# A change to a kernel

A Trainium2 kernel in Tile for eight cores. Each change is traced through the code before it is run; then its result is given, and at the end why.

## The inputs

From the reference program:

~~~python
kernel_name = 'mk_adaln_d1_jaxref_r8_b2aa2c'
~~~

The reference program's inputs, by name, type and shape, before any split over the cores:

~~~text
L0_attn_x: bfloat16 [32, 256, 128]
L0_attn_W_qkv: bfloat16 [3072, 128]
L0_attn_b_qkv: bfloat16 [3072]
L0_attn_W_o: bfloat16 [128, 1024]
L0_attn_b_o: bfloat16 [128]
L0_ffn_gate_weight: bfloat16 [32, 128]
L0_ffn_gate_bias: bfloat16 [32]
L0_ffn_w_gate: bfloat16 [32, 128, 64]
L0_ffn_w_up: bfloat16 [32, 128, 64]
L0_ffn_w_down: bfloat16 [32, 64, 128]
L0_ffn_shared_w_gate: bfloat16 [128, 64]
L0_ffn_shared_w_up: bfloat16 [128, 64]
L0_ffn_shared_w_down: bfloat16 [64, 128]
L0_ffn_anchor_w_gate: bfloat16 [16, 128, 32]
L0_ffn_anchor_w_up: bfloat16 [16, 128, 32]
L0_ffn_anchor_w_down: bfloat16 [16, 32, 128]
L0_c: bfloat16 [32, 128]
L0_wmod: bfloat16 [128, 768]
~~~

## The kernel

This version passes the check below. Lines that stand in the diff are not repeated here, as marked.

~~~python
from contextlib import ExitStack
from concourse import mybir
from concourse.kernels.custom_comms.mesh import tile_mesh_allgather_device
F32 = mybir.dt.float32
BF16 = mybir.dt.bfloat16
ACT = mybir.ActivationFunctionType
ALU = mybir.AluOpType
AX = mybir.AxisListType
NEG = -1.0e30
def input_shard_spec():
    ax = ("core_a", "core_b", "hbm")
    return {"L0_attn_x": (ax, None, None), "L0_c": (ax, None)}
def kernel(tc, ins, outs):
    nc = tc.nc
    x, out = ins["L0_attn_x"], outs[0]
    rg = [list(range(8))]
    V, A, G = nc.vector, nc.scalar, nc.gpsimd
    def mm(o, lhsT, rhs, start, stop):
        nc.tensor.matmul(o, lhsT=lhsT, rhs=rhs, start=start, stop=stop, skip_group_check=True)
    es = ExitStack()
    with es:
        cp = es.enter_context(tc.sbuf_pool(name="const", bufs=1))
        wk = es.enter_context(tc.sbuf_pool(name="work", bufs=2))
        pt = es.enter_context(tc.sbuf_pool(name="pt", bufs=4))
# ... lines 25 to 46 stand in the diff
        nc.sync.dma_start(out=borow[:], in_=ins["L0_attn_b_o"].rearrange("(o e) -> o e", o=1))
        gwn = ct([32, 128], BF16, "gwn")
        nc.sync.dma_start(out=gwn[:], in_=ins["L0_ffn_gate_weight"][:, :])
        gb16 = ct([128, 32], BF16, "gb16")
        nc.sync.dma_start(
# ... lines 52 to 66 stand in the diff
        V.memset(eps2[:], 1.1920929e-07)
        mhalf = ct([128, 4], F32, "mhalf")
        V.memset(mhalf[:], -0.5)
        maskM = ct([128, 4, 128], BF16, "maskM")
        G.memset(maskM[:], 0.0)
        G.affine_select(
            out=maskM[:], in_=maskM[:], pattern=[[0, 4], [1, 128]], compare_op=ALU.is_ge,
            fill=NEG, base=0, channel_multiplier=-1,
        )
        WqT = ct([128, 8, 128], BF16, "WqT")
        WkT = ct([128, 8, 128], BF16, "WkT")
# ... lines 78 to 84 stand in the diff
        bob = ct([1, 4, 128], BF16, "bob")
        dgb = ct([128, 4, 128], BF16, "dgb")
        gwT = ct([128, 32], BF16, "gwT")
        nT = ct([128, 1024], BF16, "nT")
        qes = ExitStack()
        qkp = qes.enter_context(tc.sbuf_pool(name="qkp", bufs=1))
        qT = qkp.tile([128, 8, 1024], BF16, name="qT")
        kT = qkp.tile([128, 8, 1024], BF16, name="kT")
        X1 = ct([128, 8, 128], F32, "X1")
        h2T = ct([128, 1024], BF16, "h2T")
        cwT = ct([48, 1024], BF16, "cwT")
        outS = ct([128, 8, 128], BF16, "outS")
        cwd = nc.dram_tensor("cwd", [48, 1024], BF16)
        wg = ct([128, 42 * 64], BF16, "wg")
# ... lines 99 to 131 stand in the diff
            sgn = ct([128, 2, 4], F32, "sgn")
            V.tensor_scalar(sgn[:], gv, 0.0, 2.0, ALU.is_ge, ALU.mult)
            V.tensor_scalar(sgn[:], sgn[:], -1.0, None, ALU.add)
            V.tensor_tensor(gc[:], gv, sgn[:], ALU.mult)
            V.scalar_tensor_tensor(gc[:], gc[:], 0.25, sgn[:], ALU.max, ALU.mult)
            dga = ct([128, 4, 128], BF16, "dga")
            for b in range(4):
                G.tensor_scalar(dga[:, b], ident[:], gc[:, 0, b:b + 1], 1.0, ALU.mult, ALU.mult)
            yield
            yield
            gp = mtile([128, 4, 128], F32)
            mm(gp[:], ones[:], dga[:], True, True)
            A.copy(gaB[:], gp[:])
            for b in range(4):
                G.tensor_scalar(dgb[:, b], ident[:], gc[:, 1, b:b + 1], 1.0, ALU.mult, ALU.mult)
            tp = mtile([128, 8, 128], BF16)
            for j in range(8):
                nc.tensor.transpose(tp[:, j], Won[:, j * 128:(j + 1) * 128], ident[:])
            woT = ct([128, 8, 128], BF16, "woT")
            A.copy(woT[:], tp[:])
            yield
            for b in range(4):
                G.tensor_tensor(WoTb[:, b], woT[:],
                                gaB[:, b].unsqueeze(1).to_broadcast([128, 8, 128]), ALU.mult)
                G.tensor_tensor(bob[:, b], borow[:], gaB[0:1, b], ALU.mult)
# ... lines 157 to 277 stand in the diff
            vc = (2 * g + par) * 256
            t0 = b * 256
            mm(vp[:], ones[0:1, :], bv[:, vc:vc + 256].unsqueeze(1).to_broadcast([1, 2, 256]), True, False)
            for k in range(2):
                mm(vp[:, k], nT[:, t0 + k * 128:t0 + k * 128 + 128], wvf[:, vc:vc + 256], False, True)
            st_[u]["vp"] = vp
        def vscale(u):
            d = st_[u]
            r = pt.tile([128, 8], F32, name="r")
            V.reciprocal(r[:], d["sm"][:])
            Vs = pt.tile([128, 8, 64], BF16, name="Vs")
            V.tensor_tensor(Vs[:], d["vp"][:].rearrange("p k (i d) -> p (k i) d", d=64),
                            r[:].unsqueeze(2).to_broadcast([128, 8, 64]), ALU.mult)
            d["Vs"] = Vs
        zts = {}
        def zstep(u, ih, eng):
            b, g, _ = units[u]
            if b not in zts:
                zts[b] = wk.tile([128, 8, 256], BF16, name="zT")
            zp = mtile([128, 2, 256], F32)
            for par, uu in ((0, u - 1), (1, u)):
                P = slice(par * 64, par * 64 + 64)
                d = st_[uu]
                for j in range(2):
                    i = 2 * ih + j
                    mm(zp[P, j], d["Vs"][:, i], d["P0"][:, i], j == 0, False)
                    mm(zp[P, j, 128:256], d["Vs"][:, 4 + i], d["P1"][:, i], False, True)
            j0 = 4 * g + 2 * ih
            if eng is A:
                A.copy(zts[b][:, j0:j0 + 2], zp[:])
            else:
                V.tensor_copy(zts[b][:, j0:j0 + 2], zp[:])
        def outproj(b):
            zT = zts[b]
            yp = mtile([128, 2, 128], F32)
            for k in range(2):
# ... lines 314 to 320 stand in the diff
            st = wk.tile([128, 2, 6], F32, name="st2")
            mv = wk.tile([128, 2, 2], F32, name="mv2")
            for k in range(2):
                V.bn_stats(st[:, k], src[:, k])
                V.bn_aggr(mv[:, k], st[:, k])
            rs = wk.tile([128, 2], F32, name="rs2")
            G.tensor_scalar(rs[:], mv[:, :, 1], 1e-5, 1.0, ALU.add, ALU.mult)
            G.tensor_tensor(rs[:], rs[:], mhalf[:, 0:2], ALU.pow)
            xh = wk.tile([128, 2, 128], BF16, name="xh2")
            for k in range(2):
                G.tensor_scalar(xh[:, k], src[:, k], mv[:, k, 0:1], rs[:, k:k + 1],
                                ALU.subtract, ALU.mult)
            yield
# ... lines 334 to 340 stand in the diff
            lp = mtile([128, 4, 32], F32)
            for k in range(4):
                mm(lp[:, k], h2T[:, t0 + k * 128:t0 + (k + 1) * 128], gwT[:], k == 0, True)
            s = wk.tile([128, 4, 32], F32, name="s")
            if hb == 0:
                A.activation(s[:], lp[:], ACT.Exp, scale=-1.0)
                V.tensor_scalar(s[:], s[:], 1.0, None, ALU.add)
                V.reciprocal(s[:], s[:])
            else:
                A.activation(s[:], lp[:], ACT.Tanh, scale=0.5)
                V.tensor_scalar(s[:], s[:], 0.5, 0.5, ALU.mult, ALU.add)
            yield
            scb = wk.tile([128, 4, 4, 8], F32, name="scb")
            scf = scb[:].rearrange("p k a b -> p k (a b)")
            V.tensor_tensor(scf, s[:], gb16[:].unsqueeze(1).to_broadcast([128, 4, 32]), ALU.add)
            m8 = wk.tile([128, 4, 4, 8], F32, name="m8")
            for k in range(4):
                for a in range(4):
                    V.max(m8[:, k, a], scb[:, k, a])
            gs = wk.tile([128, 4, 8], F32, name="gs")
            G.memset(gs[:], NEG)
            V.tensor_tensor(gs[:, :, 0:4], m8[:, :, :, 0], m8[:, :, :, 1], ALU.add)
            gm = wk.tile([128, 4, 8], F32, name="gm")
            for k in range(4):
                V.max(gm[:, k], gs[:, k])
            yield
            pen = wk.tile([128, 4, 4], F32, name="pen")
            V.tensor_tensor(pen[:], gs[:, :, 0:4], gm[:, :, 1:2].to_broadcast([128, 4, 4]), ALU.is_ge)
            V.tensor_scalar(pen[:], pen[:], -1.0, 1.0e30, ALU.add, ALU.mult)
            msk = wk.tile([128, 4, 4, 8], F32, name="msk")
            mskf = msk[:].rearrange("p k a b -> p k (a b)")
            V.tensor_tensor(
                msk[:].rearrange("p k a b -> p (k a) b"), scb[:].rearrange("p k a b -> p (k a) b"),
                pen[:].rearrange("p k a -> p (k a)").unsqueeze(2).to_broadcast([128, 16, 8]), ALU.add)
            t8 = wk.tile([128, 4, 8], F32, name="t8")
            for k in range(4):
                V.max(t8[:, k], mskf[:, k])
            w = wk.tile([128, 4, 32], F32, name="w")
            V.tensor_tensor(w[:], mskf, t8[:, :, 5:6].to_broadcast([128, 4, 32]), ALU.is_ge)
            V.tensor_tensor(w[:], w[:], s[:], ALU.mult)
            ws = wk.tile([128, 4], F32, name="ws")
            V.tensor_reduce(ws[:], w[:], AX.X, ALU.add)
            yield
            V.tensor_scalar(ws[:], ws[:], 1e-20, 5.0, ALU.add, ALU.mult)
            V.reciprocal(ws[:], ws[:])
            cw = wk.tile([128, 4, 48], BF16, name="cw")
            V.tensor_tensor(cw[:, :, 0:32], w[:], ws[:].unsqueeze(2).to_broadcast([128, 4, 32]), ALU.mult)
            oh = wk.tile([128, 4, 16, 2], F32, name="oh")
            V.tensor_tensor(oh[:].rearrange("p k a b -> p k (a b)"), mskf,
                            t8[:, :, 0:1].to_broadcast([128, 4, 32]), ALU.is_ge)
            oh2 = wk.tile([128, 4, 16], F32, name="oh2")
            V.tensor_tensor(oh2[:], oh[:, :, :, 0], oh[:, :, :, 1], ALU.max)
            V.tensor_scalar(cw[:, :, 32:48], oh2[:], 0.1, None, ALU.mult)
            yield
            tp = mtile([48, 4, 128], BF16)
            for k in range(4):
                nc.tensor.transpose(tp[:, k], cw[:, k], ident[:])
            hs = slice(t0, t0 + 512)
# ... lines 399 to 407 stand in the diff
                                  in_=av[e].unsqueeze(0).to_broadcast([32, 4, 512]))
        def moe_weights():
            V.tensor_copy(wg[0:1, 0:1], nT[0:1, 0:1])
            V.tensor_copy(wu[0:1, 0:1], nT[0:1, 0:1])
            V.tensor_copy(wd[0:1, 0:16, 0:1], nT[0:1, 0:16].unsqueeze(2))
            for t, n in ((wg, "gate"), (wu, "up")):
                nc.sync.dma_start(out=t[:, 0:2048].rearrange("h (e i) -> h e i", i=64),
                                  in_=ins["L0_ffn_w_" + n].rearrange("e h i -> h e i"))
                nc.sync.dma_start(out=t[:, 2048:2560].rearrange("h (e i) -> h e i", i=32),
                                  in_=ins["L0_ffn_anchor_w_" + n].rearrange("e h i -> h e i"))
                nc.sync.dma_start(out=t[:, 2560:2624], in_=ins["L0_ffn_shared_w_" + n][:, :])
            nc.sync.dma_start(out=wd[:, 0:16],
                              in_=ins["L0_ffn_w_down"].rearrange("(m e) i h -> (e i) m h", e=2))
# ... lines 421 to 437 stand in the diff
            def add(self, g):
                self.chains.append(g)
            def step(self):
                for g in list(self.chains):
                    try:
                        next(g)
                    except StopIteration:
                        self.chains.remove(g)
            def flush(self):
# ... lines 447 to 493 stand in the diff
            zstep(15, 1, V)
            yield
            yield from outproj(3)
# ... lines 497 to 504 stand in the diff
                c, m = items[i]
                hs = slice(c * 512, c * 512 + 512)
                n = 64 if m == 20 else 128
                g_ = gp.tile([128, 512], F32, name="g_")
                u_ = gp.tile([128, 512], F32, name="u_")
                mm(g_[0:n], wg[:, m * 128:m * 128 + n], h2T[:, hs], True, True)
                mm(u_[0:n], wu[:, m * 128:m * 128 + n], h2T[:, hs], True, True)
                s_ = pt.tile([128, 512], BF16, name="s_")
                A.activation(s_[0:n], g_[0:n], ACT.Silu)
                return g_, u_, s_, n
            def mid(i, fr):
                c, m = items[i]
# ... lines 517 to 528 stand in the diff
                    eng.tensor_tensor(a2[:], a_[:], cwB[:, m, hs], ALU.mult)
                    a_ = a2
                return a_, n
            def back(i, am):
                c, m = items[i]
                a_, n = am
                if m == 20:
                    acc[c] = gp.tile([128, 512], F32, name="op")
                mm(acc[c][:], wd[0:n, m], a_[0:n], m == 20, m == 19)
                if m == 19:
                    fo = wk.tile([128, 512], BF16, name="fo")
# ... lines 540 to 547 stand in the diff
                if i == 20:
                    fill.flush()
                if i < N:
                    fr[i] = front(i)
                if 0 <= i - 1 < N:
                    am[i - 1] = mid(i - 1, fr.pop(i - 1))
                if i < 20:
# ... lines 555 to 564 stand in the diff
~~~

## The check

Each version is built for the chip and then run in the instruction-level simulator with its race detector on. The run must end, and the outputs must be finite and agree with the reference within bounds. A version can fail by a data race, a semaphore race, a deadlock, NaN or inf, wrong values, a read of memory that it has not written, or a refusal by the build. The simulator fills memory that was never written with NaN and refuses most reads of bytes that still belong to an earlier tile. Tile gives a tile its slot at its first write; tiles of one tag take their slots in the order in which the code first writes them, while other ready work may be reordered; a deadlock over slots is found when the kernel is built.

## Change 1, to the kernel above

~~~diff
--- before.py
+++ after.py
@@ -25,22 +25,25 @@
         def ct(shape, dt, name):
             return cp.tile(shape, dt, name=name)
         X = ct([128, 8, 128], BF16, "X")
-        xv = x.rearrange("b (k p) d -> p (b k) d", p=128)
-        nc.sync.dma_start(out=X[:, 0:4], in_=xv[:, 0:4])
+        xv = x.rearrange("b (p k) d -> p b (k d)", k=2)
+        Xv = X[:].rearrange("p (b k) d -> p b (k d)", k=2)
         c4 = ct([4, 128], BF16, "c4")
         nc.scalar.dma_start(out=c4[:], in_=ins["L0_c"][:, :])
+        A.preload_act_table_set("natural_log_exp_and_others")
+        nc.sync.dma_start(out=Xv[:, 0], in_=xv[:, 0])
         wmod = ct([128, 768], BF16, "wmod")
-        nc.scalar.dma_start(out=wmod[:], in_=ins["L0_wmod"][:, :])
+        nc.sync.dma_start(out=wmod[:], in_=ins["L0_wmod"][:, :])
         Wn = ct([128, 8, 384], BF16, "Wn")
         wsrc = ins["L0_attn_W_qkv"].rearrange("(j p c) D -> p j (c D)", p=128, c=3)
-        nc.sync.dma_start(out=Wn[:, 0:4], in_=wsrc[:, 0:4])
+        nc.scalar.dma_start(out=Wn[:, 0:4], in_=wsrc[:, 0:4])
+        nc.sync.dma_start(out=Xv[:, 1], in_=xv[:, 1])
         b8 = ct([8, 384], BF16, "b8")
-        nc.scalar.dma_start(out=b8[:], in_=ins["L0_attn_b_qkv"].rearrange("(j e) -> j e", j=8))
-        nc.scalar.dma_start(out=Wn[:, 4:8], in_=wsrc[:, 4:8])
+        nc.sync.dma_start(out=b8[:], in_=ins["L0_attn_b_qkv"].rearrange("(j e) -> j e", j=8))
+        nc.sync.dma_start(out=Wn[:, 4:8], in_=wsrc[:, 4:8])
         cwB = ct([128, 20, 1024], BF16, "cwB")
         brow = cwB[0:1, 0:3].rearrange("o a b -> o (a b)")
         nc.sync.dma_start(out=brow, in_=ins["L0_attn_b_qkv"].rearrange("(o e) -> o e", o=1))
-        nc.sync.dma_start(out=X[:, 4:8], in_=xv[:, 4:8])
+        nc.sync.dma_start(out=Xv[:, 2:4], in_=xv[:, 2:4])
         Won = ct([128, 1024], BF16, "Won")
         nc.sync.dma_start(out=Won[:], in_=ins["L0_attn_W_o"][:, :])
         borow = ct([1, 128], BF16, "borow")
@@ -52,15 +55,14 @@
             out=gb16[:],
             in_=ins["L0_ffn_gate_bias"].rearrange("(o e) -> o e", o=1).to_broadcast([128, 32]),
         )
-        A.preload_act_table_set("natural_log_exp_and_others")
+        ones = ct([128, 128], BF16, "ones")
+        V.memset(ones[:], 1.0)
         ident = ct([128, 128], BF16, "ident")
         G.memset(ident[:], 1.0)
         G.affine_select(
             out=ident[:], in_=ident[:], pattern=[[1, 128]], compare_op=ALU.is_equal,
             fill=0.0, base=0, channel_multiplier=-1,
         )
-        ones = ct([128, 128], BF16, "ones")
-        V.memset(ones[:], 1.0)
         eps1 = ct([128, 1], F32, "eps1")
         V.memset(eps1[:], 1e-5)
         eps2 = ct([128, 1], F32, "eps2")
@@ -78,7 +80,7 @@
         WvT = ct([128, 8, 128], BF16, "WvT")
         wvf = WvT[:].rearrange("p a b -> p (a b)")
         WoTb = ct([128, 4, 8, 128], BF16, "WoTb")
-        bcol = ct([128, 3, 8], F32, "bcol")
+        bcol = ct([128, 8], BF16, "bcol")
         bv = ct([1, 1024], BF16, "bv")
         mod = ct([128, 6, 4], F32, "mod")
         gaB = ct([128, 4, 128], BF16, "gaB")
@@ -99,33 +101,37 @@
         wu = ct([128, 42 * 64], BF16, "wu")
         wd = ct([128, 21, 128], BF16, "wd")
         mps = es.enter_context(tc.psum_pool(name="mps", bufs=2))
+        mcur = [mps]
+        es2 = ExitStack()
         def mtile(shape, dt, name="m"):
-            return mps.tile(shape, dt, name=name, tag="m")
+            return mcur[0].tile(shape, dt, name=name, tag="m")
         def rsqrt_act(o, i, scale, eps):
             A.activation(o, i, ACT.Ln, bias=eps, scale=scale)
             A.activation(o, o, ACT.Exp, scale=-0.5)
         scT = ct([128, 2, 4], BF16, "scT")
-        def modulation():
-            sg = wk.tile([4, 128], F32, name="sg")
-            A.activation(sg[:], c4[:], ACT.Exp, scale=-1.0)
+        def warm(n):
+            ps = mtile([128, 4, 128], F32, name="warm")
+            for _ in range(n):
+                mm(ps[:], ones[:], ones[:].unsqueeze(1).to_broadcast([128, 4, 128]), True, True)
+        def mod_a():
+            cps = mtile([128, 4], BF16)
+            nc.tensor.transpose(cps[:], c4[:], ident[0:4, 0:4])
+            sg = wk.tile([128, 4], F32, name="sg")
+            A.activation(sg[:], cps[:], ACT.Exp, scale=-1.0)
             V.tensor_scalar(sg[:], sg[:], 1.0, None, ALU.add)
             V.reciprocal(sg[:], sg[:])
-            scf = wk.tile([4, 128], F32, name="scf")
-            V.tensor_tensor(scf[:], sg[:], c4[:], ALU.mult)
-            sc4 = wk.tile([4, 2, 128], BF16, name="sc4")
-            V.tensor_copy(sc4[:, 0], scf[:])
-            V.tensor_tensor(sc4[:, 1], scf[:], sc4[:, 0], ALU.subtract)
-            scps = mtile([128, 2, 4], BF16)
-            for v in range(2):
-                nc.tensor.transpose(scps[:, v], sc4[:, v], ident[0:4, 0:4])
-            V.tensor_copy(scT[:], scps[:])
+            scf = wk.tile([128, 4], F32, name="scf")
+            V.tensor_tensor(scf[:], sg[:], cps[:], ALU.mult)
+            V.tensor_copy(scT[:, 0], scf[:])
+            V.tensor_tensor(scT[:, 1], scf[:], scT[:, 0], ALU.subtract)
+        def mod_b():
             mp = mtile([128, 6, 4], F32)
             for j in range(6):
                 for v in range(2):
                     mm(mp[:, j], wmod[:, j * 128:(j + 1) * 128], scT[:, v], j == 0 and v == 0, v == 1)
             V.tensor_copy(mod[:], mp[:])
-            V.tensor_scalar(mod[:, 1], mod[:, 1], 1.0, None, ALU.add)
-            V.tensor_scalar(mod[:, 4], mod[:, 4], 1.0, None, ALU.add)
+            cv = mod[:].rearrange("p (a c) b -> p a c b", a=2)[:, :, 1]
+            V.tensor_scalar(cv, cv, 1.0, None, ALU.add)
         def gates():
             gv = mod[:].rearrange("p (a c) b -> p a c b", a=2)[:, :, 2]
             gc = ct([128, 2, 4], F32, "gc")
@@ -157,121 +163,113 @@
             tp = mtile([128, 32], BF16)
             nc.tensor.transpose(tp[:], gwn[:], ident[0:32, 0:32])
             V.tensor_copy(gwT[:], tp[:])
-        def ln1(hb):
-            late = hb == 1
-            src = X[:, 4 * hb:4 * hb + 4]
-            st = wk.tile([128, 4, 6], F32, name="st")
-            mv = wk.tile([128, 4, 2], F32, name="mv")
-            for k in range(4):
-                V.bn_stats(st[:, k], src[:, k])
+        def ln1(b):
+            late = b >= 2
+            st = wk.tile([128, 2, 6], F32, name="st")
+            mv = wk.tile([128, 2, 2], F32, name="mv")
+            for k in range(2):
+                V.bn_stats(st[:, k], X[:, 2 * b + k])
+            for k in range(2):
                 V.bn_aggr(mv[:, k], st[:, k])
-            rs = wk.tile([128, 4], F32, name="rs")
+            rs = wk.tile([128, 2], F32, name="rs")
             rsqrt_act(rs[:], mv[:, :, 1], 1.0, eps1[:])
-            xh = wk.tile([128, 4, 128], BF16, name="xh")
-            for k in range(4):
-                eng = G if late or k == 3 else V
-                eng.tensor_scalar(xh[:, k], src[:, k], mv[:, k, 0:1], rs[:, k:k + 1],
-                                  ALU.subtract, ALU.mult)
+            xh = wk.tile([128, 2, 128], BF16, name="xh")
+            for k in range(2):
+                (G if late else V).tensor_scalar(xh[:, k], X[:, 2 * b + k], mv[:, k, 0:1], rs[:, k:k + 1],
+                                                 ALU.subtract, ALU.mult)
             yield
             if late:
                 yield
+            tp = mtile([128, 2, 128], BF16)
+            for k in range(2):
+                nc.tensor.transpose(tp[:, k], xh[:, k], ident[:])
+            hT = wk.tile([128, 256], BF16, name="hT")
+            hq = wk.tile([128, 256], BF16, name="hq")
+            tpf = tp[:].rearrange("p k t -> p (k t)")
+            sa, ca = mod[:, 0, b:b + 1], mod[:, 1, b:b + 1]
+            A.activation(hq[:], tpf, ACT.Square, bias=sa, scale=ca)
+            V.tensor_scalar(hT[:], tpf, ca, sa, ALU.mult, ALU.add)
+            yield
+            sq = mtile([128, 256], F32)
+            mm(sq[:], ones[:], hq[:], True, True)
+            rr = wk.tile([128, 256], F32, name="rr")
+            rsqrt_act(rr[:], sq[:], 1.0 / 128, eps2[:])
+            (G if late else V).tensor_tensor(
+                nT[:, b * 256:b * 256 + 256].rearrange("f (p k) -> f k p", k=2),
+                hT[:].rearrange("f (k p) -> f k p", k=2), rr[:].rearrange("f (k p) -> f k p", k=2), ALU.mult)
+        def w_prep(c, W, g, eng):
             tp = mtile([128, 4, 128], BF16)
-            for k in range(4):
-                nc.tensor.transpose(tp[:, k], xh[:, k], ident[:])
-            hT = wk.tile([128, 512], BF16, name="hT")
-            hq = wk.tile([128, 512], BF16, name="hq")
-            tpf = tp[:].rearrange("p k t -> p (k t)")
-            for i in range(2):
-                b = 2 * hb + i
-                c = slice(i * 256, i * 256 + 256)
-                sa, ca = mod[:, 0, b:b + 1], mod[:, 1, b:b + 1]
-                V.tensor_scalar(hT[:, c], tpf[:, c], ca, sa, ALU.mult, ALU.add)
-                A.activation(hq[:, c], tpf[:, c], ACT.Square, bias=sa, scale=ca)
-            yield
-            sq = mtile([128, 512], F32)
-            mm(sq[:], ones[:], hq[:], True, True)
-            rr = wk.tile([128, 512], F32, name="rr")
-            rsqrt_act(rr[:], sq[:], 1.0 / 128, eps2[:])
-            (G if late else V).tensor_tensor(nT[:, hb * 512:hb * 512 + 512], hT[:], rr[:], ALU.mult)
-        def wqk_prep(c, W, eng):
-            tp = mtile([128, 8, 128], BF16)
-            for j in range(8):
-                nc.tensor.transpose(tp[:, j], Wn[:, j, c * 128:(c + 1) * 128], ident[:])
+            for j in range(4):
+                nc.tensor.transpose(tp[:, j], Wn[:, 4 * g + j, c * 128:(c + 1) * 128], ident[:])
+            dst = W[:, 4 * g:4 * g + 4]
             if eng is A:
-                A.copy(W[:], tp[:])
-            else:
-                eng.tensor_copy(W[:], tp[:])
+                A.copy(dst, tp[:])
+            else:
+                eng.tensor_copy(dst, tp[:])
         def bias_prep():
-            tp = mtile([128, 3, 8], BF16)
-            b8v = b8[:].rearrange("j (p c) -> j c p", c=3)
-            for c in range(3):
-                nc.tensor.transpose(tp[:, c], b8v[:, c], ident[0:8, 0:8])
+            tp = mtile([128, 8], BF16)
+            nc.tensor.transpose(tp[:], b8[:].rearrange("j (p c) -> j c p", c=3)[:, 1], ident[0:8, 0:8])
             V.tensor_copy(bcol[:], tp[:])
-        def wv_prep():
-            tp = mtile([128, 8, 128], BF16)
-            for j in range(8):
-                nc.tensor.transpose(tp[:, j], Wn[:, j, 256:384], ident[:])
+        def wv_prep(g):
+            tp = mtile([128, 4, 128], BF16)
+            for j in range(4):
+                nc.tensor.transpose(tp[:, j], Wn[:, 4 * g + j, 256:384], ident[:])
             wv = wvf.rearrange("p (g par j d) -> p g par j d", g=2, par=2, j=4)
-            tv = tp[:].rearrange("p a b -> p (a b)").rearrange(
-                "p (g j par d) -> p g par j d", g=2, par=2, j=4)
-            for g in range(2):
-                V.tensor_copy(wv[:, g], tv[:, g])
+            tv = tp[:].rearrange("p j (par d) -> p par j d", par=2)
+            V.tensor_copy(wv[:, g], tv)
             bsrc = brow.rearrange("o (g j par d c) -> o g c par j d", g=2, j=4, par=2, c=3)
             bdst = bv[:].rearrange("o (g par j d) -> o g par j d", g=2, par=2, j=4)
-            for g in range(2):
-                G.tensor_copy(bdst[:, g], bsrc[:, g, 2])
-        def qk(hb, j, c, eng):
-            tsl = slice(hb * 512, hb * 512 + 512)
+            G.tensor_copy(bdst[:, g], bsrc[:, g, 2])
+        def qk(b, jj, c):
+            tsl = slice(b * 256, b * 256 + 256)
             W, dst = ((WqT, qT), (WkT, kT))[c]
-            ps = mtile([128, 512], F32)
-            mm(ps[:], W[:, j], nT[:, tsl], True, True)
-            if eng is A:
-                A.activation(dst[:, j, tsl], ps[:], ACT.Identity, bias=bcol[:, c, j:j + 1])
-            else:
-                V.tensor_scalar(dst[:, j, tsl], ps[:], bcol[:, c, j:j + 1], None, ALU.add)
+            ps = mtile([128, 2, 256], F32)
+            for i in range(2):
+                mm(ps[:, i], W[:, 2 * jj + i], nT[:, tsl], True, True)
+            d = dst[:, 2 * jj:2 * jj + 2, tsl]
+            if c == 0:
+                A.copy(d, ps[:])
+            else:
+                V.tensor_tensor(d, ps[:], bcol[:, 2 * jj:2 * jj + 2].unsqueeze(2).to_broadcast([128, 2, 256]),
+                                ALU.add)
         units = [(b, g, par) for b in range(4) for g in range(2) for par in range(2)]
         st_ = {}
-        def scores(u, sps):
+        def scores(u, half):
             b, g, par = units[u]
             P = slice(par * 64, par * 64 + 64)
             t0 = b * 256
-            sp = sps.tile([128, 3, 4, 128], F32, name="sp")
-            for bank in (0, 2):
-                mm(sp[:, bank], ident[:], maskM[:], True, False)
-            for i in range(4):
-                pr = 4 * g + i
-                k0 = kT[P, pr, t0:t0 + 128]
-                q0 = qT[P, pr, t0:t0 + 128]
-                q1 = qT[P, pr, t0 + 128:t0 + 256]
-                mm(sp[:, 0, i], k0, q0, False, True)
-                mm(sp[:, 1, i], k0, q1, i == 0, True)
-            for i in range(4):
-                pr = 4 * g + i
-                mm(sp[:, 2, i], kT[P, pr, t0 + 128:t0 + 256], qT[P, pr, t0 + 128:t0 + 256], False, True)
-            st_[u] = dict(sp=sp)
-        def maxes(u):
+            d = st_.setdefault(u, {})
+            if half == 0:
+                sp = d["sA"] = sps.tile([128, 2, 4, 128], F32, name="sA")
+                nm = d["nA"] = pt.tile([128, 4], F32, name="nA")
+                mm(sp[:, 0], ident[:], maskM[:], True, False)
+                for i in range(4):
+                    k0 = kT[P, 4 * g + i, t0:t0 + 128]
+                    mm(sp[:, 0, i], k0, qT[P, 4 * g + i, t0:t0 + 128], False, True)
+                    mm(sp[:, 1, i], k0, qT[P, 4 * g + i, t0 + 128:t0 + 256], i == 0, True)
+                V.tensor_reduce(nm[:], sp[:].rearrange("p a i q -> p i a q"), AX.XY, ALU.max, negate=True)
+            else:
+                sp = d["sB"] = sps.tile([128, 4, 128], F32, name="sB")
+                nm = d["nB"] = pt.tile([128, 4], F32, name="nB")
+                mm(sp[:], ident[:], maskM[:], True, False)
+                for i in range(4):
+                    mm(sp[:, i], kT[P, 4 * g + i, t0 + 128:t0 + 256], qT[P, 4 * g + i, t0 + 128:t0 + 256],
+                       False, True)
+                V.tensor_reduce(nm[:], sp[:], AX.X, ALU.max, negate=True)
+        def exps(u, half):
             d = st_[u]
-            sp = d["sp"]
-            nm = pt.tile([128, 8], F32, name="nm")
-            V.tensor_reduce(nm[:, 0:4], sp[:, 0:2].rearrange("p a i q -> p i a q"), AX.XY, ALU.max,
-                            negate=True)
-            V.tensor_reduce(nm[:, 4:8], sp[:, 2], AX.X, ALU.max, negate=True)
-            d["nm"] = nm
-        def exps(u):
-            d = st_[u]
-            sp, nm = d["sp"], d["nm"]
-            sm = pt.tile([128, 8], F32, name="sm")
-            P0 = pt.tile([128, 4, 256], BF16, name="P0")
-            P1 = pt.tile([128, 4, 128], BF16, name="P1")
-            for i in range(4):
-                A.activation(P0[:, i].rearrange("p (a q) -> p a q", a=2), sp[:, 0:2, i], ACT.Exp,
-                             bias=nm[:, i:i + 1], accum_out=sm[:, i:i + 1])
-            yield
-            for i in range(4):
-                A.activation(P1[:, i], sp[:, 2, i], ACT.Exp, bias=nm[:, 4 + i:5 + i],
-                             accum_out=sm[:, 4 + i:5 + i])
-            d.update(sm=sm, P0=P0, P1=P1)
-            yield
+            if half == 0:
+                sm = d["sm"] = pt.tile([128, 8], F32, name="sm")
+                P0 = d["P0"] = pt.tile([128, 4, 256], BF16, name="P0")
+                for i in range(4):
+                    A.activation(P0[:, i].rearrange("p (a q) -> p a q", a=2), d["sA"][:, 0:2, i], ACT.Exp,
+                                 bias=d["nA"][:, i:i + 1], accum_out=sm[:, i:i + 1])
+            else:
+                sm = d["sm"]
+                P1 = d["P1"] = pt.tile([128, 4, 128], BF16, name="P1")
+                for i in range(4):
+                    A.activation(P1[:, i], d["sB"][:, i], ACT.Exp, bias=d["nB"][:, i:i + 1],
+                                 accum_out=sm[:, 4 + i:5 + i])
         def values(u):
             b, g, par = units[u]
             vp = mtile([128, 2, 256], F32)
@@ -314,7 +312,7 @@
                 mm(yp[:, k], ident[:], X[:, 2 * b + k], k == 0, False)
                 mm(yp[:, k], ones[0:1, :], bob[:, b], False, False)
                 for j in range(8):
-                    mm(yp[:, k], zT[:, j, k * 128:(k + 1) * 128], WoTb[:, b, j], False, j == 7)
+                    mm(yp[:, k], zT[:, j].rearrange("f (p k) -> f k p", k=2)[:, k], WoTb[:, b, j], False, j == 7)
             A.copy(X1[:, 2 * b:2 * b + 2], yp[:])
             yield
             src = X1[:, 2 * b:2 * b + 2]
@@ -334,7 +332,7 @@
             tp = mtile([128, 2, 128], BF16)
             for k in range(2):
                 nc.tensor.transpose(tp[:, k], xh[:, k], ident[:])
-            V.tensor_scalar(h2T[:, b * 256:b * 256 + 256], tp[:].rearrange("p k t -> p (k t)"),
+            V.tensor_scalar(h2T[:, b * 256:b * 256 + 256].rearrange("f (p k) -> f k p", k=2), tp[:],
                             mod[:, 4, b:b + 1], mod[:, 3, b:b + 1], ALU.mult, ALU.add)
         def router(hb):
             t0 = hb * 512
@@ -399,9 +397,10 @@
             V.tensor_copy(cwT[:, hs], tp[:].rearrange("p k t -> p (k t)"))
             nc.sync.dma_start(out=cwd[:, hs], in_=cwT[:, hs])
             ev = cwd[0:32, hs].rearrange("(m e) t -> e m t", e=2)
-            for e in range(2):
-                nc.sync.dma_start(out=cwB[e * 64:(e + 1) * 64, 0:16, hs],
-                                  in_=ev[e].unsqueeze(0).to_broadcast([64, 16, 512]))
+            for m0 in range(0, 16, 4):
+                for e in range(2):
+                    nc.sync.dma_start(out=cwB[e * 64:(e + 1) * 64, m0:m0 + 4, hs],
+                                      in_=ev[e, m0:m0 + 4].unsqueeze(0).to_broadcast([64, 4, 512]))
             av = cwd[32:48, hs].rearrange("(m e) t -> e m t", e=4)
             for e in range(4):
                 nc.sync.dma_start(out=cwB[e * 32:(e + 1) * 32, 16:20, hs],
@@ -421,17 +420,6 @@
             nc.sync.dma_start(out=wd[:, 16:20],
                               in_=ins["L0_ffn_anchor_w_down"].rearrange("(m e) i h -> (e i) m h", e=4))
             nc.sync.dma_start(out=wd[0:64, 20], in_=ins["L0_ffn_shared_w_down"][:, :])
-        modulation()
-        for _ in ln1(0):
-            pass
-        wqk_prep(0, WqT, A)
-        wqk_prep(1, WkT, V)
-        bias_prep()
-        for j in range(4):
-            qk(0, j, 0, A)
-            qk(0, j, 1, V)
-        wv_prep()
-        moe_weights()
         class Fill:
             def __init__(self):
                 self.chains = []
@@ -447,47 +435,76 @@
                 while self.chains:
                     self.step()
         fill = Fill()
-        qk1 = [(1, j, c) for j in range(8) for c in range(2)]
-        starts = {0: [lambda: ln1(1)], 1: [gates]}
-        nqk = {5: 6, 6: 6, 7: 4}
         ET = mybir.EngineType
-        with tc.psum_pool(name="sps", bufs=2) as sps, tc.manual_schedule(
-                engines={ET.PE, ET.Activation, ET.DVE}):
-            scores(0, sps)
-            maxes(0)
-            for u in range(16):
-                if u:
-                    vscale(u - 1)
-                if u + 1 < 16:
-                    if u == 7:
-                        for _ in range(4):
-                            if qk1:
-                                qk(*qk1.pop(0), V)
-                    scores(u + 1, sps)
-                    maxes(u + 1)
-                e = exps(u)
-                next(e)
-                if u and u % 2 == 0:
-                    zstep(u - 1, 0, V if u < 8 else A)
-                    zstep(u - 1, 1, V)
-                if u == 0:
-                    for j in range(4, 8):
-                        qk(0, j, 0, A)
-                        qk(0, j, 1, V)
-                for k in range(min(nqk.get(u, 0), len(qk1))):
-                    qk(*qk1.pop(0), A if k % 3 else V)
-                next(e)
-                for g in starts.get(u, []):
-                    fill.add(g())
-                fill.step()
-                if u and u % 4 == 0:
-                    fill.add(outproj(u // 4 - 1))
-                if u == 11:
-                    fill.add(router(0))
-                values(u)
-            fill.flush()
-            vscale(15)
+        man = es.enter_context(tc.manual_schedule(engines={ET.PE, ET.Activation, ET.DVE}))
+        with tc.psum_pool(name="pro", bufs=6) as pro:
+            mcur[0] = pro
+            warm(5)
+            mod_a()
+            warm(2)
+            l0, l1 = ln1(0), ln1(1)
+            next(l0)
+            mod_b()
+            warm(2)
+            next(l0)
+            w_prep(0, WqT, 0, A)
+            next(l0, None)
+            w_prep(1, WkT, 0, V)
+            bias_prep()
+            qk(0, 0, 0)
+            qk(0, 0, 1)
+            qk(0, 1, 0)
+            qk(0, 1, 1)
+            next(l1)
+            wv_prep(0)
+            mcur[0] = mps
+        moe_weights()
+        sps = es2.enter_context(tc.psum_pool(name="sps", bufs=2, reuse_waits="tile"))
+        scores(0, 0)
+        scores(0, 1)
+        scores(1, 0)
+        scores(1, 1)
+        qkw = [(b, 2 * g + i, c) for b in range(4) for g in range(2) for i in range(2) for c in range(2)][4:]
+        def nqk(n):
+            for _ in range(n):
+                if qkw:
+                    qk(*qkw.pop(0))
+        starts = {0: lambda: ln1(2), 1: gates, 4: lambda: ln1(3)}
+        for u in range(16):
+            if u:
+                vscale(u - 1)
+            exps(u, 0)
+            if u >= 2:
+                zstep(u - 1 - u % 2, u % 2, A if u >= 14 else V)
+            if u == 0:
+                w_prep(0, WqT, 1, A)
+                w_prep(1, WkT, 1, V)
+                nqk(4)
+                next(l1)
+            else:
+                nqk(3 if u == 1 else 1)
+            if u + 2 < 16:
+                scores(u + 2, 0)
+            exps(u, 1)
+            if u:
+                nqk(1)
+            if u == 0:
+                next(l1, None)
+                wv_prep(1)
+            if u in starts:
+                fill.add(starts[u]())
+            fill.step()
+            if u in (6, 10, 14):
+                fill.add(outproj((u - 6) // 4))
+            if u == 12:
+                fill.add(router(0))
+            if u + 2 < 16:
+                scores(u + 2, 1)
+            values(u)
+        vscale(15)
+        fill.flush()
         qes.close()
+        es2.close()
         lp = es.enter_context(tc.sbuf_pool(name="late", bufs=1, reuse_waits="tile"))
         def fin():
             zstep(15, 0, A)
@@ -497,8 +514,15 @@
             yield
             yield from router(1)
         fill.add(fin())
-        with tc.psum_pool(name="gup", bufs=2, reuse_waits="tile") as gp, tc.manual_schedule(
-                engines={ET.PE, ET.Activation, ET.DVE}):
+        every = [lp.tile([128, 8, 512], BF16, name=f"every{c}") for c in range(2)]
+        def send(c):
+            mine = outS[:, 4 * c:4 * c + 4].rearrange("p a b -> p (a b)")
+            tile_mesh_allgather_device(tc, every[c][:], mine, "R p f -> S p R f", replica_groups=rg)
+            for r in range(8):
+                nc.sync.dma_start(
+                    out=out[4 * r + 2 * c:4 * r + 2 * c + 2].rearrange("b (p k) d -> p b (k d)", k=2),
+                    in_=every[c][:, r].rearrange("p (b a) -> p b a", b=2))
+        with tc.psum_pool(name="gup", bufs=2, reuse_waits="tile") as gp:
             items = [(c, m) for c in range(2) for m in [20] + list(range(20))]
             acc = {}
             def front(i):
@@ -517,12 +541,7 @@
                 hs = slice(c * 512, c * 512 + 512)
                 g_, u_, s_, n = fr
                 a_ = pt.tile([128, 512], BF16, name="a_")
-                if m % 3 == 1:
-                    us = pt.tile([128, 512], BF16, name="us")
-                    A.copy(us[0:n], u_[0:n])
-                    V.tensor_tensor(a_[0:n], us[0:n], s_[0:n], ALU.mult)
-                else:
-                    V.tensor_tensor(a_[0:n], u_[0:n], s_[0:n], ALU.mult)
+                V.tensor_tensor(a_[0:n], u_[0:n], s_[0:n], ALU.mult)
                 if m < 20:
                     a2 = pt.tile([128, 512], BF16, name="a2")
                     eng = G if m % 5 in (0, 2, 4) else V
@@ -540,8 +559,10 @@
                     A.copy(fo[:], acc[c][:])
                     fp = gp.tile([128, 4, 128], F32, name="op")
                     for t in range(4):
-                        mm(fp[:, t], fo[:, t * 128:(t + 1) * 128], dgb[:, 2 * c + t // 2], t == 0, True)
+                        fv = fo[:, t // 2 * 256:t // 2 * 256 + 256].rearrange("f (p k) -> f k p", k=2)
+                        mm(fp[:, t], fv[:, t % 2], dgb[:, 2 * c + t // 2], t == 0, True)
                     V.tensor_tensor(outS[:, 4 * c:4 * c + 4], fp[:], X1[:, 4 * c:4 * c + 4], ALU.add)
+                    send(c)
             fr, am = {}, {}
             N = len(items)
             for i in range(N + 4):
@@ -555,10 +576,3 @@
                     fill.step()
                 if 0 <= i - 4 < N:
                     back(i - 4, am.pop(i - 4))
-        every = lp.tile([128, 8, 1024], BF16, name="every")
-        mine = outS[:].rearrange("p a b -> p (a b)")
-        tile_mesh_allgather_device(tc, every[:], mine, "R p f -> S p R f", replica_groups=rg)
-        for r in range(8):
-            nc.sync.dma_start(
-                out=out[4 * r:4 * r + 4].rearrange("b (k p) d -> p (b k) d", p=128),
-                in_=every[:, r].rearrange("p (a d) -> p a d", d=128))
~~~

### Trace

1. Hunks in order.
 - Loads: `X` now holds token 2p+k in `X[p, 2b+k]`. DMA queues are swapped and the table preload moves earlier.
 - Constants: `ones` moves up; `bcol` becomes [128, 8] BF16.
 - PSUM: `mtile` draws from `mcur[0]`; `warm`, `mod_a` and `mod_b` are new.
 - `ln1` works per batch, `w_prep`/`wv_prep` per half, `qk` per pair of heads. Only c == 1 gets a bias.
 - Scores split into `sA` (2 banks) and `sB` (1 bank), with `nA`, `nB`.
 - `outproj`, `h2T` and `fp` use `(p k) -> k p` views; the `cwB` loads are cut into groups of 4.
 - One manual schedule, pool `pro` (6 bufs), a new unit loop, `send(c)` called twice, and `us` removed.

2. PSUM banks. `mps` has 2 slots of tag "m", each one bank: the largest, [128,4,128] F32 and [128,8,128] BF16 among them, are 2 KiB. `pro` adds 6, which makes 8. It closes before `sps` opens with 2×2 + 2×1 = 6, and `es2.close()` precedes `gup`, where `g_`, `u_` and `op` at two slots each take 6. Eight banks hold at each stage.

3. SBUF space. `every0` and `every1` are 8×512×2 = 8 KiB each, together the former 16 KiB. `xh`, `hT`, `hq` and `rr` halve and `us` disappears. Growth is nil.

4. Token order. `hT` column k·128+p is token 2p+k. The write to `nT[...].rearrange("f (p k) -> f k p", k=2)` puts it at column 2p+k, so `nT` is in natural order and the causal mask stays valid. `outproj` takes zT columns 2p+k for `yp[:, k]`, matching the residual `X[:, 2 * b + k]`. `h2T` is written back to natural order, and `fv[:, t % 2]` returns to partition p for `X1`. The store uses `"b (p k) d -> p b (k d)"` on [128, 2, 256], the same split. All conversions pair up.

5. Does dropping the query bias change the result? `mm(sp[:, 0, i], k0, q0...)` puts keys on partitions and queries on the free axis. The max and `accum_out` run along queries, and `Vs` is scaled per key row. Within a row, bq·(k+bk) is constant and cancels in exp over its sum; q·bk varies. The kept bias is index 1 of c, added when c == 1, to `kT`. The algebra removes this doubt.

6. `bcol`: `b8` is [8, (p c)]; `[:, 1]` gives [8, 128], transposed to [128, 8], an even run of BF16. The `qk` add reads one PSUM tensor and one SBUF tensor, legal on VectorE. Both `qk` matmuls use start=True in one bank. The second clears the bank's bits but not its data, as the Trainium skill states under PSUM, and nothing accumulates there afterwards.

7. Prologue on in-order engines. `mod_a` writes `scT`. `next(l0)` makes `xh`; `mod_b` writes `mod` before the second `next(l0)` reads `sa`, `ca`. The third step writes `nT[:, 0:256]`, and `w_prep(…, 0, …)` precedes `qk(0,0..1,c)`. These give heads 0–3, all that `scores(0)` and `scores(1)` read. `cv` selects mod rows 1 and 4, the old pair. `moe_weights` reads only `nT` columns 0–15, already written. The `warm` tiles are written from `ones` and never read.

8. `qk` supply. `qkw` holds 28 entries.
 - u=0: `w_prep(…, 1, …)`, then four entries (b0, g1) before `scores(2, 0)`. `l1` finishes in the same trip.
 - u=1: three plus one give b1 g0; `scores(4, 0)` comes at u=2.
 - Then two a trip. b2 g0 falls at u=4,5, and `ln1(2)`, stepped at u=0..3, has finished `nT` for b2. `scores(8, 0)` is at u=6.
 - b3 g0 falls at u=8,9; `ln1(3)` runs at u=4..7. b3 g1 falls at u=10,11, with `scores(14, 0)` at u=12.
 The total 4+4+20 = 28 matches, and each read has an earlier writer.

9. Could the slots deadlock? `scores(u + 2, 0)` needs the `sA` of u, whose last reader `exps(u, 0)` is earlier in the same trip; `sB` likewise follows `exps(u, 1)`. In `mps`, `vp` is held from `values(u)` to `vscale(u)`, with no `mtile` between; after u=15, `vscale(15)` comes before `fill.flush()`. Other "m" tiles are evacuated by code issued before the second following tile. No wait points forward.

10. `pt` has 4 slots. `P0` of unit 0 is last read by `zstep(1, 1)` at u=3, and unit 4 writes it at u=4. Unit 2 is read until u=5 and unit 6 writes at u=6. `Vs` of unit 4 is written at u=5. Units 14 and 15 stay untouched until `fin`.

11. Chains. `zstep(u - 1 - u % 2, u % 2, …)` gives (1,0), (1,1) at u=2,3 and (13,·) at u=14,15; `fin` does 15. `outproj(0)` starts at u=7, after `zstep(3, 1)` at u=5. `zT` of b=2 is first written at u=10, after `outproj(0)` read its slot. `outproj(1)` finishes at u=13, ahead of `router(0)` in the same step because it was added earlier, so `h2T` 0–511 is complete. `values(2)` needs `wv_prep(1)`, done at u=0.

12. MoE end. `op` tiles are first written in the order acc0 (i=4), fp0 (i=24), acc1 (i=25), fp1; acc0 is freed by `A.copy(fo[:], acc[c][:])` before acc1. `mid` has one PSUM input, `u_`. `fill.step()` finishes `router(1)` at i=8, before `front(22)`.

13. Two gathers. `send(0)` reads `outS[:, 0:4]` straight after its write; `send(1)` reads the other half. Destinations are separate tiles, and each store reads its own. Does an early peer write hit bytes of `qT`/`kT` still in use? `every` lies in `late`, opened after `qes.close()`, as the former `every` was. The helper's body and its semaphores across calls are not printed, so no fault can be drawn from it.

14. Weighing. No printed line gives a stale read, a forward wait or a wrong index. The riskiest new access is the second gather beside the first, closed as far as shown by the separate `every{c}` tiles and `outS` slices. The `nT` reads are closed by the trip counts of step 8. The forecast is a pass, with residual doubt on the helper being called twice inside the manual schedule.

Verdict before the run: it passes the check (chance of passing: 81 in 100).

### Result

The version passed the check.

## Why change 1 passed

A near version read memory that it had not written, or went out of bounds:

~~~text
concourse.bass_interp.WorkerFailure: Worker process crashed during simulation: 1 (exit code 1), 2 (exit code 1), 3 (exit code 1), 4 (exit code 1), 5 (exit code 1), 6 (exit code 1), 7 (exit code 1), 8 (exit code 1)
Worker 1 raised RuntimeError: Attempt to read data for sbuf tensor kT_159 (id: 35) accessed memory that's uninitialized
(The other workers' errors are in this exception's `raised`, and on stderr.)
~~~

From that version to this one:

~~~diff
--- before.py
+++ after.py
@@ -470,5 +470,5 @@
                 if qkw:
                     qk(*qkw.pop(0))
-        starts = {1: gates, 2: lambda: ln1(2), 5: lambda: ln1(3)}
+        starts = {0: lambda: ln1(2), 1: gates, 4: lambda: ln1(3)}
         for u in range(16):
             if u:
@@ -483,5 +483,5 @@
                 next(l1)
             else:
-                nqk(1)
+                nqk(3 if u == 1 else 1)
             if u + 2 < 16:
                 scores(u + 2, 0)
~~~

The riskiest place is the supply of `qT`/`kT` ahead of `scores(u + 2, 0)`: a block must be written, in code order, before the unit that reads it. After `u == 0` has issued the four entries of batch 0, group 1, `nqk(3 if u == 1 else 1)` plus the later `nqk(1)` issue all four entries of batch 1, group 0 at u=1. `scores(4, 0)` comes at u=2.

The near version issued `nqk(1)` twice at u=1 and once at u=2 before `scores(4, 0)`: three entries. The missing fourth is `c == 1` of the second pair, blocks 2 and 3 of `kT` for batch 1. That agrees with the message, "sbuf tensor kT_159 ... uninitialized"; it does not name the read, but only `scores` reads `kT`, units 0 to 3 have all their blocks by then, and `scores(4, 1)` follows the fourth entry, so the first read that can fail is in `scores(4, 0)`.

The faster supply puts batch 2 at u=4 and batch 3 at u=8. A late `ln1` takes four steps, so starts 0 and 4 finish `nT` at u=3 and u=7. Starts 2 and 5 would finish at u=5 and u=8, after those reads (not run in this combination).

The rule that a read needs an earlier write comes from the check and the message; the order comes from the code.

On a chip. No chip run of this version is shown, and a pass in the simulator leaves that open.

The trace in hindsight. The forecast was right. Step 8 decided it: its counts, 4 at u=0, "three plus one" at u=1, then two a trip for u=2 to 11, recount to 28 and place each block before its reader. It also ties `ln1(2)` to u=0..3 and `ln1(3)` to u=4..7, both confirmed by the yields.

The words on heads in steps 1 and 7 are false: a block of `qT` or `kT` has 128 partitions and `P` picks 64 of them, so a block holds two heads; `qk` fills a pair of blocks, which is four heads, and the prologue gives blocks 0–3, which is eight heads. The order that those steps argue from stands. Step 13 rested on the unprinted gather helper. The passing result settles its doubt about two calls under the manual schedule for this simulator run only.

To carry over. When work is handed out in small portions per loop trip, count the portions issued before each consumer, and recount the producers feeding them whenever the pace changes.
